# A change to a kernel

A Trainium2 kernel in raw Bass. Each change is traced through the code before it is run; then its result is given, and at the end why.

## The inputs

The reference program's inputs, by name, type and shape:

~~~text
L0_attn_x: float32 [1, 2048, 256]
L0_attn_q_a_w: float32 [682, 256]
L0_attn_q_a_ln: float32 [682]
L0_attn_q_b_w: float32 [2048, 682]
L0_attn_kv_a_w: float32 [96, 256]
L0_attn_kv_a_ln: float32 [32]
L0_attn_kv_b_w: float32 [3072, 32]
L0_attn_o_w: float32 [256, 2048]
L0_ffn_gate_w: float32 [256, 32]
L0_ffn_w_gate: float32 [32, 256, 176]
L0_ffn_w_up: float32 [32, 256, 176]
L0_ffn_w_down: float32 [32, 176, 256]
L0_ffn_sw_gate: float32 [256, 352]
L0_ffn_sw_up: float32 [256, 352]
L0_ffn_sw_down: float32 [352, 256]
L0_c: float32 [1, 256]
L0_wmod: float32 [256, 1536]
~~~

## The kernel

This version passes the check below. Parts that the changes do not touch are left out, as marked.

~~~python
from contextlib import ExitStack
import numpy as np
import concourse.bass as bass
from concourse import mybir
F32 = mybir.dt.float32
F32R = mybir.dt.float32r
F16 = mybir.dt.float16
I32 = mybir.dt.int32
U32 = mybir.dt.uint32
ALU = mybir.AluOpType
ACT = mybir.ActivationFunctionType
AX = mybir.AxisListType
ds = bass.ds
P = 128
S = 2048
D = 256
T = S // P
DK = D // P
H = 16
# ... lines 20 to 24 left out
KA = ROPE + C
# ... lines 26 to 31 left out
E = 32
TOPK = 6
GROUPS = 4
EPG = E // GROUPS
# ... lines 36 to 40 left out
SLOT_TILES = S * TOPK // P + E
STEPS_V = 4 * 4 + 2
MX = 2 * T
SCALE = float(1.0 / np.sqrt(np.float32(QK)))
# ... lines 45 to 47 left out
CP = 64
NB = 8
class Chain:
    def __init__(self, engine, semaphore):
        self.engine, self.semaphore, self.before, self.now = engine, semaphore, 0, 0
    def __call__(self, instruction):
        instruction.then_inc(self.semaphore, 1)
        self.now += 1
        self.engine.wait_ge(self.semaphore, self.before + self.now)
    def enter(self, i, each):
        self.start, self.each = self.before + self.now, each
        self.before, self.now = self.start + i * each, 0
    def leave(self, end, unit=1):
        assert self.now == self.each * unit, (self.now, self.each, unit)
        self.before, self.now = self.start + end * self.each, 0
def program(nc, a, out):
    top = ExitStack()
    with top:
        def sb(stack, name, cols, dt=F32, parts=P):
            return stack.enter_context(nc.sbuf_tensor(name, [parts, cols], dt))
        x = sb(top, "x", T * D)
        ident = sb(top, "ident", P)
        ones = sb(top, "ones", P)
# ... lines 71 to 76 stand in the diff
        with att:
            hT = sb(att, "hT", DK * S)
            weff = sb(att, "weff", DK * H * KA)
            c_hi = sb(att, "c_hi", T * CP, F16)
            c_lo = sb(att, "c_lo", T * CP, F16)
            cosq = sb(att, "cosq", S)
            sinq = sb(att, "sinq", S)
# ... lines 84 to 91 stand in the diff
        def sb(name, cols, dt=F32):
            return st.enter_context(nc.sbuf_tensor(name, [P, cols], dt))
        def pb(name, banks=1):
            return st.enter_context(nc.psum_tensor(name, [P, 512 * banks], F32))
        def sem(name):
            return st.enter_context(nc.semaphore(name))
# ... lines 98 to 107 left out
        wv = cbar[:, H * D:H * D + H * C]
# ... lines 109 to 116 left out
        rstd = sb("rstd", T)
# ... lines 118 to 141 left out
        var_ready = sem("var_ready")
# ... lines 143 to 165 left out
        block = st.enter_context(nc.Block())
        NLW = 9
        @block.sync
        def _(sp):
# ... lines 170 to 180 left out
            sp.dma_start(cosq[0:ROPE, :], a["cos"]).then_inc(ld_w, 16)
            sp.dma_start(sinq[0:ROPE, :], a["sin"]).then_inc(ld_w, 16)
# ... lines 183 to 198 left out
        def _(gp):
            step = Chain(gp, pool)
            step(gp.memset(ident[:, :], 0.0))
            step(gp.affine_select(out=ident[:, :], in_=ident[:, :], compare_op=ALU.not_equal, fill=1.0,
                                  base=0, pattern=[[-1, P]], channel_multiplier=1))
            step(gp.memset(ones[:, :], 1.0))
            step(gp.memset(k_hi[KA:KS, :].bitcast(F32), 1.0))
            step(gp.memset(k_lo[KA:KS, :].bitcast(F32), 0.0))
            step(gp.memset(fold[:, :], 0.0))
            step(gp.memset(caug[:, :], 0.0))
            step(gp.memset(caug[:, :].rearrange("p (t n) -> p t n", t=T)[:, :, C:C + 1], 1.0))
            step(gp.tensor_copy(fold[0:ROPE, :].rearrange("p (h n) -> p h n", h=H)[:, :, 0:ROPE],
                                ident[0:ROPE, 0:ROPE].rearrange("p (h n) -> p h n", h=1).to_broadcast([ROPE, H, ROPE])))
            gp.sem_inc(consts, 4)
        @block.scalar
        def _(act):
            act.wait_ge(ld_mod, 32)
            act.activation(ccol[:, DK:2 * DK], ccol[:, 0:DK], ACT.Exp, scale=-1.0).then_inc(exp_c, 1)
            act.wait_ge(var_ready, 1)
            act.activation(rstd[:, :], tmp16[:, 0:T], ACT.Sqrt).then_inc(rstd_ready, 1)
# ... lines 219 to 242 left out
            act.activation(rq[:, :], tmp16[:, 0:T], ACT.Sqrt).then_inc(roots_ready, 1)
            act.activation(rc[:, :], tmp16[:, T:2 * T], ACT.Sqrt).then_inc(roots_ready, 1)
            with act.Fori(0, H // 2) as trip_no:
                h = trip_no * 2
                for u in range(2):
                    act.wait_ge(a_mm, h + u + 3)
                    for r in range(RT):
                        n = P if r < RT - 1 else RL
                        src = pw[u][0:n, (r // 3) * 512 + (r % 3) * KA:(r // 3) * 512 + (r % 3 + 1) * KA]
                        last = act.activation(afold[0:n, ds((h + u) * KA + r * H * KA, KA)], src, ACT.Copy,
                                              scale=lnq[0:n, r:r + 1])
# ... lines 254 to 261 left out
        def _(v):
# ... lines 263 to 279 left out
            v.tensor_scalar(tmp16[:, 0:T], var, 1e-5, None, ALU.add).then_inc(var_ready, 1)
            for c in range(3):
                v.wait_ge(mod_mm, c + 1)
                v.tensor_copy(mod[:, c * 512:(c + 1) * 512], pw[c % 2][:, 0:512]).then_inc(mod_used, 1)
# ... lines 284 to 296 left out
            def norm(n, u):
# ... lines 298 to 302 left out
                v.tensor_tensor(hb, hb, mod[:, 0:D], ALU.add).then_inc(h_ready, 1)
# ... lines 304 to 320 left out
            v.tensor_scalar(tmp16[:, 0:T], tmp16[:, 0:T], 1.0 / QR, 1e-6, ALU.mult, ALU.add).then_inc(sums_ready, 1)
            v.tensor_scalar(tmp16[:, T:2 * T], s3[:, :, 2], 1.0 / C, 1e-6, ALU.mult, ALU.add).then_inc(sums_ready, 1)
# ... lines 323 to 327 left out
            with v.Fori(0, T // 4) as q:
# ... lines 329 to 347 left out
                v.tensor_tensor(k_lo[0:KA, ds(q * QC, QC)], kraw[0:KA, :],
                                k_hi[0:KA, ds(q * QC, QC)].bitcast(F32), ALU.subtract).then_inc(k_used, 1)
# ... lines 350 to 362 left out
            for g in range(T // 4):
# ... lines 364 to 367 left out
                v.tensor_copy(cosq[ROPE:KA, tok], pt[g % 2][ROPE:KA, :]).then_inc(rq_used, 1)
# ... lines 369 to 375 left out
        def _(pe):
# ... lines 377 to 439 left out
            for n in range(3 * DK):
                c, k = n // DK, n % DK
                if n < T // 4:
# ... lines 443 to 445 left out
                    pe.matmul(pt[n % 2][:, :], ones[:, :], (rot_a, rot_b)[n % 2][:, :], start=True,
# ... lines 447 to 456 left out
            for g in range(4):
                if g >= 2:
                    pe.wait_ge(ov_used, g - 1)
                for j in range(4):
                    h = 4 * g + j
# ... lines 462 to 468 stand in the diff
            return st.enter_context(nc.sbuf_tensor(name, [P, cols], dt))
        def pb(name, cols=QC):
            return st.enter_context(nc.psum_tensor(name, [P, cols], F32))
        def sem(name):
            return st.enter_context(nc.semaphore(name))
# ... lines 474 to 505 left out
        zeroed = sem("zeroed")
        vec = sem("vec")
        def plan(g, first=False, more=True, after=True):
            at = [[] for _ in range(12)]
            begin, end, done = {0: (2, 11, 0), 1: (1, 12, 9), 2: (0, 12, 20), 3: (0, 0, 32)}[g]
            if more:
                for slot in range(begin, end):
                    at[slot].append(("max", done + slot - begin))
            if g == 0 and not first:
# ... lines 515 to 525 left out
        block = st.enter_context(nc.Block())
        @block.sync
        def _(sp):
            rows = slots_dram.rearrange("(n p r) d -> n p (r d)", p=P, r=4)
# ... lines 530 to 536 stand in the diff
            gp.wait_ge(zero_rows, 1)
            for u in range(2):
                gp.memset(q_lo[u][KA:KS, :].bitcast(F32), 0.0).then_inc(zero_rows, 1)
                gp.wait_ge(zero_rows, u + 2)
            gp.memset(zeros[:, :], 0.0).then_inc(zero_rows, 1)
            with gp.Fori(0, H) as h:
                for s in range(STEPS):
                    n = h * STEPS + s
                    gp.wait_ge(p_ready, n + 3)
                    gp.wait_ge(o_mm, n + 1)
                    gp.tensor_tensor(prob_lo[s % NB][:, :], prob[s % 2][:, :], prob_hi[s % NB][:, :],
                                     ALU.subtract).then_inc(lo_ready, 1)
        @block.scalar
        def _(act):
            w3 = weff[:, :].rearrange("p (k n) -> p k n", k=DK)
            def copy_wq(h):
                act.copy(wq[:, :].rearrange("p (k n) -> p k n", k=DK), w3[:, :, ds(h * KA, KA)]).then_inc(wq_ready, 1)
            def head(h, more=True):
                for s in range(STEPS):
                    n = h * STEPS + s
                    act.wait_ge(s_mm, n + 1)
                    act.wait_ge(lo_ready, n + 1)
                    act.wait_ge(o_mm, n + 1)
                    act.activation(prob[s % 2][:, :], p_s[s % 2][:, :], ACT.Exp, bias=prob_scale[:, :],
                                   scale=SCALE)
                    act.activation(prob_hi[s % NB][:, :], p_s[s % 2][:, :], ACT.Exp, bias=prob_scale[:, :],
                                   scale=SCALE).then_inc(p_ready, 1)
                    if s == 9 and more:
                        act.wait_ge(x_mm, x_use(2 * h, ("project", 1)) + 1)
                        copy_wq(h + 1)
            act.preload_act_table(ACT.Exp)
            copy_wq(0)
            with act.Fori(0, H - 1) as h:
                head(h)
            head(H - 1, more=False)
        @block.vector
        def _(v):
            step = Chain(v, vec)
            def project(m, c, half, use):
# ... lines 576 to 581 left out
                v.tensor_tensor(rot[0:HALF, :], p_x[HALF:ROPE, :], sinq[HALF:ROPE, tok], ALU.mult).then_inc(x_used, 1)
# ... lines 583 to 650 left out
        def _(pe):
# ... lines 652 to 681 left out
            def scores(part, kt, m, half, rows_use):
                if part == 0:
                    if kt == 0:
                        pe.wait_ge(x_used, rows_use + 2)
                    pe.wait_ge(p_ready, 16 * m + kt + 1)
                keys = slice(kt * P, (kt + 1) * P)
                kk, qq = ((k_hi, q_hi), (k_hi, q_lo), (k_lo, q_hi))[part]
                for j in range(2):
                    last = pe.matmul(p_s[kt % 2][:, j * QC:(j + 1) * QC], kk[0:KS, keys],
                                     qq[half][0:KS, j * QC:(j + 1) * QC], start=(part == 0), stop=(part == 2))
                if part == 2:
                    last.then_inc(s_mm, 1)
# ... lines 694 to 704 left out
            def half_head(h, half, first=False, more=True, after=True):
                m = 2 * h + half
                for g in range(4):
                    at = plan(g, first, more, after)
                    for slot in range(12):
                        kt, part = 4 * g + 2 + slot // 3, slot % 3
# ... lines 711 to 735 left out
            for kt in range(2):
                for part in range(3):
                    scores(part, kt, 0, 0, 3)
            project(0, 0, 1, 4)
            half_head(0, 0, first=True)
            half_head(0, 1)
            with nc.Fori(1, H - 1, engines=[pe.engine], hint_back_edge=True) as h:
                half_head(h, 0)
                half_head(h, 1)
# ... lines 745 to 757 stand in the diff
            return st.enter_context(nc.sbuf_tensor(name, [parts, cols], dt))
        def pb(name):
            return st.enter_context(nc.psum_tensor(name, [P, 512], F32))
        def sem(name):
            return st.enter_context(nc.semaphore(name))
        U = 8
        UNITS = 2 * T
# ... lines 765 to 778 stand in the diff
        mv = sb("mv2", T * 2)
        rstd = sb("rstd2", T)
# ... lines 781 to 793 left out
        gmask = sb("gmask", T * GROUPS)
# ... lines 795 to 799 left out
        picked = sb("picked", E)
# ... lines 801 to 813 left out
        later = sb("later", TOPK)
# ... lines 815 to 821 left out
        bank = [pb(f"bank{n}") for n in range(8)]
        p_ct = p_g = bank[0:2]
        p_y = bank[2:4]
# ... lines 825 to 831 stand in the diff
        vec = sem("vec3")
        col_mm = sem("col_mm3")
# ... lines 834 to 838 left out
        var_ready = sem("var_ready3")
        root_ready = sem("root_ready3")
        h_ready = sem("h_ready3")
        t_mm = sem("t_mm3")
        t_ready = sem("t_ready3")
        l_mm = sem("l_mm3")
        sc_ready = sem("sc_ready3")
# ... lines 846 to 852 left out
        slots_ready = sem("slots_ready3")
# ... lines 854 to 871 left out
        y_mm = sem("y_mm4")
        y_ready = sem("y_ready")
# ... lines 874 to 894 stand in the diff
                e = sp.value_load(tile_expert[0:1, ds(i + u, 1)], min_val=0, max_val=E - 1)
                sp.wait_ge(y_mm, i + u + 1)
                sp.dma_start(w[u][:, :], a["experts"][ds(e, 1), :, :].rearrange("a p n -> (a p) n")).then_inc(w_ld[u], 16)
            def load_rows(i, u, first=False):
                r = sp.value_load(tile_row[0:1, ds(i + u, 1)], min_val=0, max_val=E * S)
                if not first:
                    sp.wait_ge(y_ready, i + u - U + 3)
                sp.dma_start(rows[u][:, :], slots_dram[ds(r, P), :]).then_inc(row_ld[u], 16)
            sp.wait_ge(tables, 2)
            for u in range(U):
                load_weights(0, u)
            sp.wait_ge(scattered, 16 * TOPK * T)
            for u in range(U):
                load_rows(0, u, first=True)
            with sp.Fori(1, SLOT_TILES // U) as trip_no:
                i = trip_no * U
                for u in range(U):
                    load_weights(i, u)
                    load_rows(i, u)
        @block.gpsimd
        def _(gp):
            step = Chain(gp, pool)
            step(gp.memset(ones[:, :], 1.0))
            step(gp.memset(gpad[:, :].rearrange("p (t n) -> p t n", t=T)[:, :, GROUPS:8], -1.0))
            step(gp.memset(gpad[:, :].rearrange("p (t n) -> p t n", t=T)[:, :, 8:PADG], 2.0))
            step(gp.memset(gkey[:, :], 2.0))
# ... lines 921 to 927 stand in the diff
            for n in range(2):
                down = ws[n][0:MH, WIN:WIN + WOUT].rearrange("p (k d) -> p k d", k=2)
                gate_b = mod[0:MH, 5 * D:6 * D].rearrange("p (k d) -> p k d", k=1).to_broadcast([MH, 2, D])
                gp.tensor_tensor(down, down, gate_b, ALU.mult).then_inc(folded, 1)
            for g, (first, last) in enumerate(GROUP):
                gp.wait_ge(slots_ready, g + 1)
                for t in range(first, last):
                    for j in range(TOPK):
                        gp.indirect_dma_start(
                            out=slots_dram[0:E * S, :],
                            out_offset=bass.IndirectOffsetOnAxis(ap=slot[:, t * 8 + j:t * 8 + j + 1], axis=0),
                            in_=hall[:, t * RW:(t + 1) * RW], in_offset=None).then_inc(scattered, 16)
            with gp.Fori(0, SLOT_TILES // U) as trip_no:
                for u in range(U):
                    gp.wait_ge(y_ready, trip_no * U + u + 3)
                    gp.sem_inc(issued, 1)
                    gp.indirect_dma_start(
                        out=ranked_dram, out_offset=bass.IndirectOffsetOnAxis(ap=dest[u][:, :], axis=0),
                        in_=y[u][:, :], in_offset=None).then_inc(ranked[u], 16)
            for s in ranked:
                gp.wait_ge(s, 16 * SLOT_TILES // U)
        @block.scalar
        def _(act):
# ... lines 951 to 955 left out
            def modulate(dst, src, done):
                for k in range(DK):
                    last = act.activation(dst[:, k * P:(k + 1) * P], src[:, k * P:(k + 1) * P], ACT.Identity,
                                          bias=mcol[:, DK + k:DK + k + 1], scale=mcol[:, k:k + 1])
                last.then_inc(done, 1)
# ... lines 961 to 977 stand in the diff
            act.preload_act_table(ACT.Silu)
            def shared_silu(n):
# ... lines 980 to 994 left out
            def copy_rows(n, u):
                act.wait_ge(r_mm, n + U + 1)
                act.wait_ge(g_mm, n + 1)
                modulate(rT[u % 2], p_r[u % 2], r_used)
# ... lines 999 to 1002 left out
            def copy_hidden(n, u):
                act.wait_ge(h_mm, n + 3)
                act.wait_ge(y_mm, n + U - 1)
# ... lines 1006 to 1015 stand in the diff
                copy_rows(n + 1, n + 1)
            with act.Fori(0, (SLOT_TILES - U) // U) as trip_no:
# ... lines 1018 to 1020 left out
            for u in range(U):
                trip(SLOT_TILES - U + u, u, U - 1 - u)
        @block.vector
        def _(v):
            step = Chain(v, vec)
            def token_tile(t):
                xt = x[:, t * D:(t + 1) * D]
                v.wait_ge(att_mm, t + 1)
                v.tensor_tensor(xt, p_y[t % 2][:, 0:D], xt, ALU.add).then_inc(x_used, 1)
                v.wait_ge(x_used, t + 1)
                step(v.bn_stats(stats[:, t * 6:(t + 1) * 6], xt))
                step(v.bn_aggr(mv[:, t * 2:(t + 1) * 2], stats[:, t * 6:(t + 1) * 6]))
                v.tensor_scalar(rstd[:, t:t + 1], mv[:, t * 2 + 1:t * 2 + 2], 1e-5, None, ALU.add).then_inc(var_ready, 1)
            def normalize(t):
                xt = x[:, t * D:(t + 1) * D]
                v.wait_ge(root_ready, t + 1)
                step(v.reciprocal(rstd[:, t:t + 1], rstd[:, t:t + 1]))
# ... lines 1038 to 1054 stand in the diff
                step(v.tensor_copy(t3(gkey, 8)[:, first:last, 0:2], t3(gtop, 8)[:, first:last, 0:2]))
                for t in tiles:
# ... lines 1057 to 1068 stand in the diff
                step(v.tensor_copy(t3(ekey, 8)[:, first:last, 0:TOPK], t3(etop, 8)[:, first:last, 0:TOPK]))
                for t in tiles:
                    done = v.match_replace(erep[:, t * PADE:(t + 1) * PADE], ekey[:, t * 8:(t + 1) * 8],
                                           epad[:, t * PADE:(t + 1) * PADE], -5.0)
                step(done)
# ... lines 1074 to 1083 stand in the diff
                v.wait_ge(pos_mm, g + 1)
                step(v.scalar_tensor_tensor(out=val[:, cols], in0=p_pos[:, cols], scalar=1.0, in1=chosen[:, cols],
                                            op0=ALU.add, op1=ALU.mult))
                for t in range(first, last):
                    done = v.max(vtop[:, t * 8:(t + 1) * 8], val[:, t * E:(t + 1) * E])
                step(done)
                top = t3(vtop, 8)[:, first:last, 0:TOPK]
                step(v.tensor_scalar(t3(hall, RW)[:, first:last, D + 1:RW], top, -1.0, None, ALU.add))
                v.tensor_scalar(t3(slot, 8)[:, first:last, 0:TOPK], top, -1.0, None, ALU.add).then_inc(slots_ready, 1)
            def tile_table():
                v.wait_ge(cnt_mm, 1)
                step(v.tensor_tensor(tmp[:, :].rearrange("p (e n) -> p e n", n=T),
                                     p_l[:, 0:E].rearrange("p (e n) -> p e n", n=1).to_broadcast([P, E, T]),
                                     limits[:, :].rearrange("p (e n) -> p e n", n=T), ALU.is_gt))
                step(v.tensor_reduce(ntiles[:, :], tmp[:, :].rearrange("p (e n) -> p e n", n=T), AX.X, ALU.add))
# ... lines 1099 to 1115 left out
                v.tensor_scalar(spread[:, P:2 * P], ident[:, :], tcol[:, 3:4], None, ALU.mult).then_inc(spread_ready, 1)
            def keep_table():
                v.wait_ge(spread_mm, 1)
                step(v.tensor_scalar(own_slot[:, :], p_l[:, 0:P], numbers[:, 0:1], None, ALU.add))
                v.tensor_copy(tile_row[0:1, :], p_l[0:1, 0:P]).then_inc(tables, 1)
                v.tensor_copy(tile_expert[0:1, :], p_l[0:1, P:2 * P]).then_inc(tables, 1)
            def weigh_tokens(j):
                if j < 0:
                    step(v.tensor_tensor(wn[:, :], sc[:, :], chosen[:, :], ALU.mult))
                    step(v.tensor_reduce(wsum[:, :], t3(wn), AX.X, ALU.add))
                    step(v.reciprocal(wsum[:, :], wsum[:, :]))
                    step(v.tensor_tensor(t3(wn), t3(wn), wsum[:, :].rearrange("p (t n) -> p t n", n=1).to_broadcast([P, T, E]),
                                         ALU.mult))
                    return
                step(v.tensor_tensor(t3(pick), t3(val), t3(vtop, 8)[:, :, j:j + 1].to_broadcast([P, T, E]), ALU.is_equal))
                step(v.tensor_tensor(pick[:, :], pick[:, :], wn[:, :], ALU.mult))
# ... lines 1132 to 1151 stand in the diff
                    v.wait_ge(sh_mm, n - 1)
                v.tensor_tensor(hid[n % 2][:, :], ex[n % 2][:, :], p_g[n % 2][:, M:2 * M], ALU.mult).then_inc(s_hid, 1)
            for n in range(2):
                shared_hid(n)
# ... lines 1156 to 1172 stand in the diff
                v.wait_ge(h_mm, n + 1)
                v.tensor_tensor(hid[u % 2][:, :], ex[u % 2][:, :], up, ALU.mult).then_inc(hid_ready, 1)
            def address(i, u, again):
# ... lines 1176 to 1179 left out
                step(v.tensor_reduce(count[:, 0:1], later[:, :], AX.X, ALU.add))
                step(v.scalar_tensor_tensor(out=count[:, 1:2], in0=count[:, 0:1], scalar=float(S), in1=rows[u][:, D:D + 1],
                                            op0=ALU.mult, op1=ALU.add))
                v.tensor_tensor(dest[u][:, :], count[:, 1:2], own[:, ds(i + u, 1)], ALU.max)
            def copy_routed(i, u):
                v.wait_ge(y_mm, i + u + U + 1)
                v.tensor_tensor(y[u][:, :], p_y[u % 2][:, 0:D], mod[:, 5 * D:6 * D], ALU.mult).then_inc(y_ready, 1)
            def routed_tiles(i, again=True, left=U + 2):
# ... lines 1188 to 1203 left out
        def _(pe):
# ... lines 1205 to 1211 left out
            def project(t):
# ... lines 1213 to 1215 left out
                for g in range(4):
                    last = pe.matmul(p_y[t % 2][:, 0:D], ctb[t % 2][:, g * P:(g + 1) * P], wov[:, g * D:(g + 1) * D],
                                     start=(g == 0), stop=(g == 3))
                last.then_inc(att_mm, 1)
            def turn_h(t):
# ... lines 1221 to 1223 left out
                for k in range(DK):
                    last = pe.transpose(p_t[t % 2][:, k * P:(k + 1) * P], hall[:, t * RW + k * P:t * RW + (k + 1) * P],
                                        ident[:, :])
                last.then_inc(t_mm, 1)
            def logits(t):
                pe.wait_ge(t_ready, t + 1)
                for k in range(DK):
                    last = pe.matmul(p_l[:, t * E:(t + 1) * E], h2T[:, t * D + k * P:t * D + (k + 1) * P],
                                     gate[:, k * E:(k + 1) * E], start=(k == 0), stop=(k == DK - 1))
                last.then_inc(l_mm, 1)
# ... lines 1234 to 1239 stand in the diff
                wide = lambda z, m: z.rearrange("p (t e) -> p t e", t=1).to_broadcast([P, m, E])
                pe.matmul(p_pos[:, first * E:last * E], lower[:, :], chosen[:, first * E:last * E], start=True, stop=False,
                          skip_group_check=True)
                for i in range(n - 1):
                    pe.matmul(p_pos[:, (first + i + 1) * E:last * E].rearrange("p (t e) -> p t e", e=E), ones[:, :],
# ... lines 1245 to 1256 stand in the diff
                pe.matmul(p_l[:, 0:2 * P], ones[:, :], spread[:, :], start=True, stop=True).then_inc(spread_mm, 1)
            for n, part in enumerate((4, 4, 3, 3)):
# ... lines 1259 to 1278 stand in the diff
            def shared_gate(n):
                t = n // 2
# ... lines 1281 to 1286 left out
            def shared_turn(n):
# ... lines 1288 to 1290 left out
                for k in range(2):
                    last = pe.transpose(p_h[n % 2][0:MH, k * P:(k + 1) * P], hid[n % 2][:, k * MH:(k + 1) * MH], ident[:, :])
# ... lines 1293 to 1302 left out
                last.then_inc(sd_mm, 1)
            pe.wait_ge(ld_ws, 32)
# ... lines 1305 to 1312 stand in the diff
                if n + 2 < UNITS:
# ... lines 1314 to 1319 stand in the diff
                pe.wait_ge(r_used, n + 1)
                for k in range(DK):
                    last = pe.transpose(p_r[u % 2][:, k * P:(k + 1) * P], rows[u % U][:, k * P:(k + 1) * P], ident[:, :])
                last.then_inc(r_mm, 1)
            def gate_up(n, u, ring):
                pe.wait_ge(r_used, n + 3)
                pe.wait_ge(w_ld[u % U], ring)
# ... lines 1327 to 1331 left out
            def turn_hidden(n, u):
                pe.wait_ge(hid_ready, n + 3)
                pe.wait_ge(h_used, n + 1)
                for k in range(2):
                    last = pe.transpose(p_h[u % 2][0:MH, k * P:(k + 1) * P], hid[u % 2][:, k * MH:(k + 1) * MH], ident[:, :])
# ... lines 1337 to 1342 left out
                                     w[u % U][0:MH, WIN + k * D:WIN + (k + 1) * D], start=(k == 0), stop=(k == 1))
                last.then_inc(y_mm, 1)
# ... lines 1345 to 1354 stand in the diff
            turn_rows(0, 0, 16)
            for n in range(2):
                gate_up(n, n, 16)
                turn_rows(n + 1, n + 1, 16)
            with pe.Fori(0, (SLOT_TILES - U) // U) as trip_no:
# ... lines 1360 to 1362 left out
            for u in range(U):
                trip(SLOT_TILES - U, u, 16 * (SLOT_TILES // U), U - 1 - u)
def combine(nc, x, weight, ranked_dram, out):
    st = ExitStack()
    with st:
        def sb(name, cols, dt=F32):
            return st.enter_context(nc.sbuf_tensor(name, [P, cols], dt))
        def sem(name):
            return st.enter_context(nc.semaphore(name))
# ... lines 1372 to 1398 stand in the diff
                    sum_j = v.scalar_tensor_tensor(out=xt, in0=got[t % B][:, j * D:(j + 1) * D],
# ... lines 1400 to 1406 stand in the diff
    given = {n: np.asarray(v) for n, v in inputs.items()}
    f32 = np.float32
# ... lines 1409 to 1417 left out
    angle = (inv[:, None] * np.arange(S, dtype=f32)[None, :]).astype(f32).astype(np.float64)
    cos, sin = np.cos(angle).astype(f32), np.sin(angle).astype(f32)
    sw_gate, sw_up, sw_down = (given[f"L0_ffn_sw_{n}"] for n in ("gate", "up", "down"))
# ... lines 1421 to 1461 left out
~~~

## The check

Each version is built for the chip and then run in the instruction-level simulator with its race detector on. The run must end, and the outputs must be finite and agree with the reference within bounds. A version can fail by a data race, a semaphore race, a deadlock, NaN or inf, wrong values, a read of memory that it has not written, or a refusal by the build. The simulator fills memory that was never written with NaN and refuses most reads of bytes that still belong to an earlier tile.

## Change 1, to the kernel above

~~~diff
--- before.py
+++ after.py
@@ -71,6 +71,8 @@
         mod = sb(top, "mod", 6 * D)
         wov = sb(top, "wov", 4 * D)
         cbar = sb(top, "cbar", T * HC)
+        sizes = {"gate": DK * E, "lower": P, "limits": E * T, "numbers": 1, "tokens": T, "own": SLOT_TILES, "regions": E}
+        routing = [sb(top, name, cols) for name, cols in sizes.items()]
         slots_dram = nc.dram_tensor("expert_rows", [E * S + 4 * P, RW], F32, kind="Internal").ap()
         ranked_dram = nc.dram_tensor("ranked_out", [SLOT_TILES * P + TOPK * S, D], F32, kind="Internal").ap()
         att = ExitStack()
@@ -84,8 +86,8 @@
             k_hi = sb(att, "k_hi", S, F32R)
             k_lo = sb(att, "k_lo", S, F32R)
             mods_and_weights(nc, a, x, ident, ones, mod, wov, hT, weff, c_hi, c_lo, cosq, sinq, k_hi, k_lo, cbar)
-            attention(nc, hT, weff, c_hi, c_lo, cosq, sinq, k_hi, k_lo, ident, slots_dram, cbar)
-        ffn(nc, a, x, ident, mod, wov, cbar, slots_dram, ranked_dram, out)
+            attention(nc, hT, weff, c_hi, c_lo, cosq, sinq, k_hi, k_lo, ident, a, routing, slots_dram, cbar)
+        ffn(nc, a, x, ident, mod, wov, cbar, routing, slots_dram, ranked_dram, out)
 def mods_and_weights(nc, a, x, ident, ones, mod, wov, hT, weff, c_hi, c_lo, cosq, sinq, k_hi, k_lo, cbar):
     st = ExitStack()
     with st:
@@ -462,7 +464,7 @@
                     last = pe.matmul(pk[g % 2][C * j:C * (j + 1), 0:D], wv[:, h * C:(h + 1) * C],
                                      woT[:, h * D:(h + 1) * D], start=True, stop=True)
                 last.then_inc(ov_mm, 1)
-def attention(nc, hT, weff, c_hi, c_lo, cosq, sinq, k_hi, k_lo, ident, slots_dram, cbar):
+def attention(nc, hT, weff, c_hi, c_lo, cosq, sinq, k_hi, k_lo, ident, a, routing, slots_dram, cbar):
     st = ExitStack()
     with st:
         def sb(name, cols, dt=F32):
@@ -530,7 +532,13 @@
             sp.wait_ge(zero_rows, 4)
             with sp.Fori(0, E * S // (4 * P) + 1) as n:
                 sp.dma_start(rows[ds(n, 1), :, :].rearrange("a p n -> (a p) n"), zeros[:, :]).then_inc(zeroed, 16)
-            sp.wait_ge(zeroed, 16 * (E * S // (4 * P) + 1))
+            gate, lower, limits, numbers, tokens, own, regions = routing
+            for k in range(DK):
+                sp.dma_start(gate[:, k * E:(k + 1) * E], a["gate"][k * P:(k + 1) * P, :]).then_inc(zeroed, 16)
+            for name, tensor in (("lower", lower), ("limits", limits), ("numbers", numbers), ("tokens", tokens), ("own", own),
+                                 ("regions", regions)):
+                sp.dma_start(tensor[:, :], a[name]).then_inc(zeroed, 16)
+            sp.wait_ge(zeroed, 16 * (E * S // (4 * P) + 1 + DK + 6))
         @block.gpsimd
         def _(gp):
             gp.memset(prob_scale[:, :], float(np.log(P_SCALE))).then_inc(zero_rows, 1)
@@ -745,13 +753,13 @@
             half_head(H - 1, 0, after=False)
             half_head(H - 1, 1, more=False, after=False)
             turn(2 * H - 1, 5 * 2 * H - 1)
-def ffn(nc, a, x, ident, mod, wov, cbar, slots_dram, ranked_dram, out):
+def ffn(nc, a, x, ident, mod, wov, cbar, routing, slots_dram, ranked_dram, out):
     outer = ExitStack()
     with outer:
         weight = outer.enter_context(nc.sbuf_tensor("weight", [P, T * 8], F32))
-        mixture(nc, a, x, ident, mod, wov, cbar, weight, slots_dram, ranked_dram)
+        mixture(nc, a, x, ident, mod, wov, cbar, routing, weight, slots_dram, ranked_dram)
         combine(nc, x, weight, ranked_dram, out)
-def mixture(nc, a, x, ident, mod, wov, cbar, weight, slots_dram, ranked_dram):
+def mixture(nc, a, x, ident, mod, wov, cbar, routing, weight, slots_dram, ranked_dram):
     st = ExitStack()
     with st:
         def sb(name, cols, dt=F32, parts=P):
@@ -765,14 +773,9 @@
         PADG = 16
         PADE = E + 8
         GROUP = ((0, 2), (2, 8), (8, 16))
-        gate = sb("gate", DK * E)
-        lower = sb("lower", P)
+        gate, lower, limits, numbers, tokens, own, regions = routing
         ones = sb("ones2", P)
-        limits = sb("limits", E * T)
-        numbers = sb("numbers", 1)
-        tokens = sb("tokens", T)
-        own = sb("own", SLOT_TILES)
-        chosen_before = sb("chosen_before", (len(GROUP) + 1) * E)
+        chosen_before = [regions] + [sb(f"chosen_before{n}", E) for n in range(len(GROUP))]
         ws = [sb("ws0", WIN + WOUT), sb("ws1", WIN + WOUT)]
         ctb = [sb("ctb0", HC), sb("ctb1", HC)]
         stats = sb("stats2", T * 6)
@@ -825,7 +828,6 @@
         p_t = p_h = bank[4:6]
         p_l, p_pos = bank[6], bank[7]
         p_r = bank[6:8]
-        ld = sem("ld3")
         ld_ws = sem("ld_ws3")
         pads = sem("pads3")
         pool = sem("pool3")
@@ -874,21 +876,13 @@
         issued = sem("issued")
         ranked = [sem(f"ranked{n}") for n in range(U)]
         block = st.enter_context(nc.Block())
-        NLD = 9
+        END = len(GROUP) - 1
         CREDIT = {r_mm: U, r_used: 2, g_mm: 2, hid_ready: 2, h_mm: 2, h_used: 2, y_mm: U, y_ready: 2}
         t3 = lambda z, n=E: z[:, :].rearrange("p (t n) -> p t n", n=n)
         @block.sync
         def _(sp):
             for s, n in CREDIT.items():
                 sp.sem_inc(s, n)
-            for k in range(DK):
-                sp.dma_start(gate[:, k * E:(k + 1) * E], a["gate"][k * P:(k + 1) * P, :]).then_inc(ld, 16)
-            sp.dma_start(tokens[:, :], a["tokens"]).then_inc(ld, 16)
-            sp.dma_start(lower[:, :], a["lower"]).then_inc(ld, 16)
-            sp.dma_start(chosen_before[:, 0:E], a["regions"]).then_inc(ld, 16)
-            sp.dma_start(limits[:, :], a["limits"]).then_inc(ld, 16)
-            sp.dma_start(numbers[:, :], a["numbers"]).then_inc(ld, 16)
-            sp.dma_start(own[:, :], a["own"]).then_inc(ld, 32)
             for n in range(2):
                 sp.dma_start(ws[n][:, :], a["experts"][E + n, :, :]).then_inc(ld_ws, 16)
             def load_weights(i, u):
@@ -921,7 +915,6 @@
             step(gp.memset(ekey[:, :], 2.0))
             gp.memset(epad[:, :].rearrange("p (t n) -> p t n", t=T)[:, :, E:PADE], 2.0).then_inc(pads, 1)
             gp.wait_ge(pads, 1)
-            gp.wait_ge(ld, 16 * NLD)
             gp.tensor_copy(t3(hall, RW)[:, :, D], tokens[:, :]).then_inc(pads, 1)
             gp.wait_ge(pads, 2)
             gp.wait_ge(ld_ws, 32)
@@ -961,17 +954,17 @@
             act.wait_ge(col_ready, 1)
             for t in range(2):
                 copy_turned(t)
-            for t in range(T + 1):
-                if t < T:
-                    act.wait_ge(var_ready, t + 1)
-                    act.activation(rstd[:, t:t + 1], rstd[:, t:t + 1], ACT.Sqrt).then_inc(root_ready, 1)
-                if t >= 1:
+            for t in range(T + 2):
+                if 1 <= t <= T:
                     act.wait_ge(t_mm, t)
                     modulate(h2T[:, (t - 1) * D:t * D], p_t[(t - 1) % 2], t_ready)
                 if t + 2 < T:
                     copy_turned(t + 2)
+                if t < T:
+                    act.wait_ge(var_ready, t + 1)
+                    act.activation(rstd[:, t:t + 1], rstd[:, t:t + 1], ACT.Sqrt).then_inc(root_ready, 1)
                 for g, (first, last) in enumerate(GROUP):
-                    if last == t:
+                    if last + 1 == t:
                         cols = slice(first * E, last * E)
                         act.wait_ge(l_mm, last)
                         act.activation(sc[:, cols], p_l[:, cols], ACT.Exp, scale=-1.0).then_inc(sc_ready, 1)
@@ -1006,10 +999,10 @@
                 act.copy(hidT[u % 2][:, :], p_h[u % 2][0:MH, 0:2 * P]).then_inc(h_used, 1)
             def trip(n, u, left=U):
                 copy_hidden(n, u)
+                if left >= 3:
+                    copy_rows(n + 3, u + 3)
                 if left >= 2:
                     silu_gate(n + 2, u + 2)
-                if left >= 3:
-                    copy_rows(n + 3, u + 3)
             copy_rows(0, 0)
             for n in range(2):
                 silu_gate(n, n)
@@ -1038,17 +1031,17 @@
                 v.tensor_scalar(hall[:, t * RW:t * RW + D], xt, mv[:, t * 2:t * 2 + 1], rstd[:, t:t + 1],
                                 ALU.subtract, ALU.mult).then_inc(h_ready, 1)
             by_group = lambda z, n: z.rearrange("p (t g n) -> p t g n", t=n, g=GROUPS)
-            def choose(g):
+            def scores(g):
                 first, last = GROUP[g]
                 n = last - first
-                tiles = range(first, last)
                 cols = slice(first * E, last * E)
-                four = slice(first * GROUPS, last * GROUPS)
-                wide = lambda z: z[:, four].rearrange("p (t g n) -> p t g n", t=n, n=1).to_broadcast([P, n, GROUPS, EPG])
                 v.wait_ge(sc_ready, g + 1)
                 step(v.tensor_scalar(sc[:, cols], sc[:, cols], 1.0, None, ALU.add))
                 step(v.reciprocal(sc[:, cols], sc[:, cols]))
                 step(v.tensor_reduce(t3(gpad, PADG)[:, first:last, 0:GROUPS], by_group(sc[:, cols], n), AX.X, ALU.max))
+            def best_groups(g):
+                first, last = GROUP[g]
+                tiles = range(first, last)
                 for t in tiles:
                     done = v.max(gtop[:, t * 8:(t + 1) * 8], gpad[:, t * PADG:t * PADG + 8])
                 step(done)
@@ -1057,12 +1050,21 @@
                     done = v.match_replace(grep[:, t * PADG:(t + 1) * PADG], gkey[:, t * 8:(t + 1) * 8],
                                            gpad[:, t * PADG:(t + 1) * PADG], -5.0)
                 step(done)
+            def inside_groups(g):
+                first, last = GROUP[g]
+                n = last - first
+                cols = slice(first * E, last * E)
+                four = slice(first * GROUPS, last * GROUPS)
+                wide = lambda z: z[:, four].rearrange("p (t g n) -> p t g n", t=n, n=1).to_broadcast([P, n, GROUPS, EPG])
                 step(v.tensor_scalar(t3(gmask, GROUPS)[:, first:last], t3(grep, PADG)[:, first:last, 0:GROUPS], -5.0, None,
                                      ALU.is_equal))
                 step(v.tensor_scalar(gpen[:, four], gmask[:, four], -1.0, None, ALU.add))
                 step(v.tensor_tensor(by_group(tmp[:, cols], n), by_group(sc[:, cols], n), wide(gmask), ALU.mult))
                 inside = t3(epad, PADE)[:, first:last, 0:E].rearrange("p t (g n) -> p t g n", g=GROUPS)
                 step(v.tensor_tensor(inside, by_group(tmp[:, cols], n), wide(gpen), ALU.add))
+            def best_experts(g):
+                first, last = GROUP[g]
+                tiles = range(first, last)
                 for t in tiles:
                     done = v.max(etop[:, t * 8:(t + 1) * 8], epad[:, t * PADE:t * PADE + E])
                 step(done)
@@ -1074,10 +1076,19 @@
                 v.tensor_scalar(t3(chosen)[:, first:last], t3(erep, PADE)[:, first:last, 0:E], -5.0, None,
                                 ALU.is_equal).then_inc(chosen_ready, 1)
                 v.wait_ge(chosen_ready, g + 1)
+            def count_group(g):
+                first, last = GROUP[g]
+                n = last - first
+                cols = slice(first * E, last * E)
                 step(v.tensor_reduce(picked[:, :], chosen[:, cols].rearrange("p (t e) -> p e t", t=n), AX.X, ALU.add))
-                v.tensor_tensor(chosen_before[:, (g + 1) * E:(g + 2) * E], chosen_before[:, g * E:(g + 1) * E], picked[:, :],
+                v.tensor_tensor(chosen_before[g + 1][:, :], chosen_before[g][:, :], picked[:, :],
                                 ALU.add).then_inc(before_ready, 1)
                 v.wait_ge(before_ready, g + 1)
+            def choose(g):
+                scores(g)
+                best_groups(g)
+                inside_groups(g)
+                best_experts(g)
             def place(g):
                 first, last = GROUP[g]
                 cols = slice(first * E, last * E)
@@ -1132,20 +1143,18 @@
                 step(v.tensor_reduce(t3(weight, 8)[:, :, j], t3(pick), AX.X, ALU.add))
             v.wait_ge(col_mm, 1)
             v.tensor_copy(mcol[:, :], p_y[0][:, :].rearrange("p (n c) -> p n c", n=4)[:, :, 0]).then_inc(col_ready, 1)
-            v.wait_ge(ld, 16 * NLD)
             v.wait_ge(pads, 1)
             for t in range(T + 1):
+                if t >= 1:
+                    normalize(t - 1)
                 if t < T:
                     token_tile(t)
-                if t >= 1:
-                    normalize(t - 1)
                 for g in range(len(GROUP) - 1):
                     if t == GROUP[g][1] + 1:
                         choose(g)
+                        count_group(g)
                     if t == GROUP[g][1] + 2:
                         place(g)
-            choose(len(GROUP) - 1)
-            place(len(GROUP) - 1)
             def shared_hid(n):
                 v.wait_ge(s_silued, n + 1)
                 if n >= 2:
@@ -1156,17 +1165,29 @@
             for n in range(UNITS):
                 if n + 2 < UNITS:
                     shared_hid(n + 2)
+                if n == 0:
+                    scores(END)
+                if n == 1:
+                    best_groups(END)
                 if n == 2:
+                    inside_groups(END)
+                if n == 3:
+                    best_experts(END)
+                if n == 4:
+                    count_group(END)
+                if n == 5:
+                    place(END)
+                if n == 7:
                     tile_table()
-                if n == 6:
+                if n == 10:
                     keep_table()
                 if n % 2 == 1:
                     t = n // 2
                     v.wait_ge(sd_mm, n + 1)
                     v.tensor_tensor(x[:, t * D:(t + 1) * D], p_y[t % 2][:, 0:D], x[:, t * D:(t + 1) * D],
                                     ALU.add).then_inc(s_added, 1)
-                if n % 3 == 0 and n >= 9 and n // 3 - 4 < TOPK:
-                    weigh_tokens(n // 3 - 4)
+                if n % 2 == 0 and 12 <= n < 12 + 2 * (TOPK + 1):
+                    weigh_tokens((n - 14) // 2)
             def silu(n, u):
                 up = p_g[u % 2][:, M:2 * M]
                 v.wait_ge(silued, n + 1)
@@ -1234,6 +1255,7 @@
             def positions(g):
                 first, last = GROUP[g]
                 n = last - first
+                pe.wait_ge(pads, 1)
                 pe.wait_ge(chosen_ready, g + 1)
                 if g:
                     pe.wait_ge(before_ready, g)
@@ -1245,12 +1267,12 @@
                               wide(chosen[:, (first + i) * E:(first + i + 1) * E], n - 1 - i), start=False, stop=False,
                               skip_group_check=True)
                 pe.matmul(p_pos[:, first * E:last * E].rearrange("p (t e) -> p t e", e=E), ones[:, :],
-                          wide(chosen_before[:, g * E:(g + 1) * E], n), start=False, stop=True,
+                          wide(chosen_before[g][:, :], n), start=False, stop=True,
                           skip_group_check=True).then_inc(pos_mm, 1)
             def count_chosen():
                 pe.wait_ge(before_ready, len(GROUP))
                 pe.wait_ge(sc_ready, len(GROUP))
-                pe.matmul(p_l[:, 0:E], ones[:, :], chosen_before[:, len(GROUP) * E:(len(GROUP) + 1) * E], start=True,
+                pe.matmul(p_l[:, 0:E], ones[:, :], chosen_before[len(GROUP)][:, :], start=True,
                           stop=True).then_inc(cnt_mm, 1)
             def spread_table():
                 pe.wait_ge(spread_ready, 1)
@@ -1259,20 +1281,18 @@
                 c = part * D + n % 2 * P
                 last = pe.transpose(p_y[0][:, n * P:(n + 1) * P], mod[:, c:c + P], ident[:, :])
             last.then_inc(col_mm, 1)
-            pe.wait_ge(ld, 16 * NLD)
-            pe.wait_ge(pads, 1)
             for t in range(2):
                 turn_att(t)
             pe.wait_ge(col_ready, 1)
-            for t in range(T + 1):
+            for t in range(T + 2):
                 if t < T:
                     project(t)
-                if t >= 1:
+                if t >= 2:
+                    logits(t - 2)
+                if 1 <= t <= T:
                     turn_h(t - 1)
                 if t + 2 < T:
                     turn_att(t + 2)
-                if t >= 1:
-                    logits(t - 1)
                 for g in range(len(GROUP) - 1):
                     if t == GROUP[g][1] + 2:
                         positions(g)
@@ -1305,8 +1325,6 @@
             pe.wait_ge(folded, 2)
             for n in range(2):
                 shared_gate(n)
-            positions(len(GROUP) - 1)
-            count_chosen()
             pe.wait_ge(x_used, T)
             for n in range(UNITS):
                 shared_turn(n)
@@ -1314,6 +1332,10 @@
                     shared_gate(n + 2)
                 shared_down(n)
                 if n == 4:
+                    positions(END)
+                if n == 5:
+                    count_chosen()
+                if n == 9:
                     spread_table()
             def turn_rows(n, u, ring):
                 pe.wait_ge(row_ld[u % U], ring)
@@ -1345,10 +1367,10 @@
             def trip(i, u, ring, left=U):
                 n = i + u
                 turn_hidden(n, u)
+                if left >= 3:
+                    turn_rows(n + 3, u + 3, ring + (16 if u + 3 >= U else 0))
                 if left >= 2:
                     gate_up(n + 2, u + 2, ring + (16 if u + 2 >= U else 0))
-                if left >= 3:
-                    turn_rows(n + 3, u + 3, ring + (16 if u + 3 >= U else 0))
                 down(n, u)
             pe.wait_ge(tables, 2)
             pe.wait_ge(s_added, T)
@@ -1372,27 +1394,38 @@
         B = 8
         got = [sb(f"got{n}", TOPK * D) for n in range(B)]
         loaded = [sem(f"loaded{n}") for n in range(B)]
-        done = sem("done5")
+        done = [sem(f"done5{n}") for n in range(B)]
         written = sem("written5")
         vec = sem("vec5")
+        pool = sem("pool5")
+        scaled = sem("scaled5")
+        ours = [t for t in range(T) if t % 8 not in (1, 4, 6)]
+        theirs = [t for t in range(T) if t % 8 in (1, 4, 6)]
         block = st.enter_context(nc.Block())
         @block.sync
         def _(sp):
             ranks = ranked_dram[SLOT_TILES * P:SLOT_TILES * P + TOPK * S, :].rearrange("(j t p) d -> t p j d", j=TOPK, p=P)
             for t in range(T):
                 if t >= B:
-                    sp.wait_ge(done, t - B + 1)
+                    sp.wait_ge(done[t % B], 1)
                 sp.dma_start(got[t % B][:, :].rearrange("p (j d) -> p j d", j=TOPK), ranks[t, :, :, :]).then_inc(loaded[t % B], 16)
         @block.scalar
         def _(act):
-            for t in range(T):
-                act.wait_ge(done, t + 1)
-                act.dma_start(out[t * P:(t + 1) * P, :], x[:, t * D:(t + 1) * D]).then_inc(written, 16)
+            for t in range(T + 2):
+                if t in theirs:
+                    act.wait_ge(loaded[t % B], 16 * (t // B + 1))
+                    for j in range(TOPK):
+                        part = got[t % B][:, j * D:(j + 1) * D]
+                        last = act.activation(part, part, ACT.Copy, scale=weight[:, t * 8 + j:t * 8 + j + 1])
+                    last.then_inc(scaled, 1)
+                if t >= 2:
+                    act.wait_ge(done[(t - 2) % B], (t - 2) // B + 1)
+                    act.dma_start(out[(t - 2) * P:(t - 1) * P, :], x[:, (t - 2) * D:(t - 1) * D]).then_inc(written, 16)
             act.wait_ge(written, 16 * T)
         @block.vector
         def _(v):
             step = Chain(v, vec)
-            for t in range(T):
+            for t in ours:
                 xt = x[:, t * D:(t + 1) * D]
                 v.wait_ge(loaded[t % B], 16 * (t // B + 1))
                 for j in range(TOPK):
@@ -1400,7 +1433,18 @@
                                                    scalar=weight[:, t * 8 + j:t * 8 + j + 1], in1=xt, op0=ALU.mult, op1=ALU.add)
                     if j < TOPK - 1:
                         step(sum_j)
-                sum_j.then_inc(done, 1)
+                sum_j.then_inc(done[t % B], 1)
+        @block.gpsimd
+        def _(gp):
+            step = Chain(gp, pool)
+            for n, t in enumerate(theirs):
+                g = got[t % B]
+                xt = x[:, t * D:(t + 1) * D]
+                gp.wait_ge(scaled, n + 1)
+                step(gp.tensor_tensor(g[:, 0:3 * D], g[:, 0:3 * D], g[:, 3 * D:6 * D], ALU.add))
+                step(gp.tensor_tensor(xt, xt, g[:, 0:D], ALU.add))
+                step(gp.tensor_tensor(xt, xt, g[:, D:2 * D], ALU.add))
+                gp.tensor_tensor(xt, xt, g[:, 2 * D:3 * D], ALU.add).then_inc(done[t % B], 1)
 def kernel(**inputs):
     import concourse.bacc as bacc
     from concourse.bass_utils import run_bass_kernel_spmd
~~~

### Trace

1. Hunks, in the diff's order.
 - `program`: seven routing tables move to `top`. Columns are 64+128+512+1+16+128+32 = 881, or 3524 bytes per partition.
 - `attention`: its sync queue loads those tables and counts them on `zeroed`.
 - `ffn`/`mixture`: `routing` is passed through, `chosen_before` becomes a list, and `ld` with its waits goes.
 - Scalar token loop: `T + 2` trips; modulate, copy, Sqrt, then Exp at `last + 1 == t`.
 - Scalar and tensor expert trips: row work comes before gate work.
 - Vector: `choose` is split, normalize precedes token_tile, and group 2 moves into the shared loop.
 - Tensor: `pads` wait moves into `positions`; logits lag by two; `positions(END)`, `count_chosen` and `spread_table` move to n = 4, 5, 9.
 - `combine`: per-slot `done`, and tiles 1, 4, 6 mod 8 go to scalar and gpsimd.

2. Space. The 3524 bytes now also live through the first two phases. Several allocations there are left out, so no total can be formed.

3. Table loads. Zeroing issues 32*2048/512 + 1 = 129 DMAs, then DK = 2 gate pieces and 6 tensors follow. The wait is 16*(129+2+6) = 2192, exactly 137 increments of 16. The Trainium skill says only the full count means all data landed, and this wait is the full count. The old `NLD = 9` against eight DMAs is explained by `own` incrementing by 32. The tables are therefore written before `mixture` starts, and `regions` is `chosen_before[0]`.

4. Does removing the early `pads` wait on the tensor engine expose `ones2`? The first uses are in `positions`, which now begins `pe.wait_ge(pads, 1)`. `pads` is incremented by the epad memset, issued after the chained `step(gp.memset(ones...))`. `count_chosen` and `spread_table` come later on the same queue. Closed.

5. Do the reordered token loops deadlock? Trip t = 3:
 - tensor: project(3), logits(1) (t_ready 2, from scalar trip 2), turn_h(2), turn_att(5);
 - vector: normalize(2) needs root_ready 3, from scalar trip 2; then token_tile(3), then choose(0);
 - scalar: modulate(2) needs t_mm 3, then copy_turned(5), Sqrt(3) needing var_ready 4, then Exp(0) needing l_mm 2.

 Each wait points at work issued earlier. At t = 17, scalar does only Exp(2) with l_mm 16, fed by logits(15) in tensor trip 17. No cycle is visible.

6. Is `p_l` (bank 6) still protected while Exp reads it? Group 0 is (0, 2). The Exp reads `p_l[:, 0:64]` in scalar trip 3, after `act.wait_ge(l_mm, last)` with last = 2, so logits(0) and logits(1) are complete. The next writer of the same bank is logits(2), into columns 64:96, on the same 128 partitions. Its only printed wait is `pe.wait_ge(t_ready, t + 1)`, that is t_ready 3.

7. Who raises t_ready to 3? modulate(2), with `last.then_inc(done, 1)`. Before the change, Exp(0) stood at the end of scalar trip 2 and modulate(2) in trip 3, so t_ready 3 implied that the Exp was over. After it, modulate(2) opens trip 3 and Exp(0) closes the same trip. t_ready 3 no longer says anything about the Exp.

8. Could something else in tensor trip 4 hold logits(2)? Before it stands only project(4), whose first lines are left out. It needs its turned tile, made by copy_turned(4) in scalar trip 2, and `p_y[0]`, emptied by token_tile(2). Even a stricter wait on token_tile(3) would precede Exp(0) without implying it. What Exp(0) produces is sc_ready 1, consumed by `scores(0)` on vector. That reaches the tensor engine through chosen_ready in `positions(0)`, later in trip 4 than logits(2). Vector's normalize(3), which turn_h(3) awaits, comes after choose(0), but turn_h(3) also follows logits(2). Nothing printed orders the two.

9. Is it harmless because the columns differ? The Trainium skill's PSUM page says a TensorE write and a ScalarE read in one bank and quadrant at the same time collide even at disjoint columns, and must be guarded by bank and quadrant. Both touch all four quadrants of bank 6, so disjoint columns do not help. Timing may keep them apart: scalar still has copy_turned(5), Sqrt(3) and a table switch to run, while logits(2) is two short matmuls. That is likelihood, not an order.

10. Group 1 repeats it: last = 8, Exp(1) in scalar trip 9 after modulate(8); logits(8) in tensor trip 10 waits only for t_ready 9. Group 2 is safe: no logits follow logits(15), and count_chosen, the next writer of bank 6, has `pe.wait_ge(sc_ready, len(GROUP))`.

11. Does `p_t` stay safe? turn_h(3) overwrites tile 1's bank in trip 4, after logits(2) on the same queue saw t_ready 3. Modulate(1) had ended. Closed.

12. Shared loop. positions(END) at tensor n = 4 needs chosen_ready 3 from vector n = 3. Vector there needs shared_gate(5), issued at tensor n = 3. count_chosen at n = 5 needs before_ready 3 from vector n = 4; place at vector 5 needs pos_mm 3 from tensor 4. tile_table at vector 7 uses cnt_mm from tensor 5, spread_table at tensor 9 uses vector 7, and keep_table at vector 10 uses tensor 9. weigh_tokens runs j = -1 at n = 12 to j = 5 at n = 24, after place. All are satisfiable.

13. Expert trips. copy_rows(n+3) waits r_mm n+12 and g_mm n+4; with credit 2, the latter is gate_up(n+1), the last reader of that `rT`. gate_up(n+2) waits r_used n+5, which is copy_rows(n+2). The swap holds, since turn_rows(n+3) needs only copy_rows(n+1).

14. `combine`. Slot 1 holds tiles 1 and 9, both gpsimd's, so each `done` has one incrementing engine. The sync queue reloads slot 1 for t = 9 after done[1] = 1, set by the last reader of the slot. Scalar scales tile 1 under loaded[1] = 16 and raises scaled to 1; gpsimd waits `scaled, n + 1` and chains its sums. The last store is t = 15 at trip 17, waiting done[7] = 2. The operands are SBUF only, legal for gpsimd. Closed.

15. Weighing. The single fault found is the lost order between the groups' Exp reads of bank 6 and the next tile's logits write, met first at group 0. It is certain as a missing order, but only possible as an actual overlap in time. The forecast is a PSUM bank conflict reported as a data race. Unseen wait lines and a checker that looks only at simultaneous access leave some room for a pass.

Verdict before the run: it fails with a data race (chance of passing: 36 in 100).

### Result

The version failed with a data race.

~~~text
PsumBankConflict: PSUM bank conflict (core 0): PE WRITE(bank6) and the earlier Activation READ(bank6) both use PSUM bank 6, partitions 0-31, and nothing orders them: the earlier instruction is Activation instruction #1243 and engine PE is only synchronized with Activation instructions through #1240.
Prior Instruction I-5790 : ACT Activation wait:S[l_mm3]>=2 out=[dt.float32@sc_set:[[512, 128], [1, 64]]] in=[dt.float32@bank6_set:[[512, 128], [1, 64]], 0, -1, 0] func=ActivationFunctionType.Exp  update:S[sc_ready3]++1
Current Instruction I-7441 :  PE Matmult wait:S[t_ready3]>=3 out=[dt.float32@bank6_set+64:[[512, 128], [1, 32]]] in=[dt.float32@gate_set:[[64, 128], [1, 32]], dt.float32@h2T_set+512:[[4096, 128], [1, 128]]] start_tensor_calc=True stop_tensor_calc=False tile_size=(128, 128) tile_position=(0, 0) 
~~~

## Trying a fix

Steps 6 to 8 found it: the Activation READ #1243 (l_mm3>=2, columns 0:64) is Exp(0), and the PE WRITE at bank6+64 under t_ready3>=3 is logits(2). Step 10 gives group 1. Each group's first later logits must wait for the preceding Exp's sc_ready.

~~~diff
--- before.py
+++ after.py
@@ -1248,4 +1248,7 @@
                 last.then_inc(t_mm, 1)
             def logits(t):
+                for g in range(1, len(GROUP)):
+                    if t == GROUP[g][0]:
+                        pe.wait_ge(sc_ready, g)
                 pe.wait_ge(t_ready, t + 1)
                 for k in range(DK):
~~~

logits(2) and logits(8) now wait for sc_ready 1 and 2, raised by Exp(0) and Exp(1) in scalar trips 3 and 9. Those need only l_mm 2 and 8, from tensor trips 3 and 9, plus var_ready from token_tile(3) and token_tile(9), so no cycle is visible. No space or count changes. The main risk is a second fault behind the first one, in the shared loop, the expert trips or combine, where some waits are left out. Chance of passing: 85 in 100.

The patched version passed the check.

The pass confirms that the missing order was what stopped the check; the patched version was not run on a chip. The wait cures the fault: it holds the tensor queue at logits(2) and logits(8) until the preceding Exp has finished. The forecast's "need only l_mm 2 and 8" omits `act.wait_ge(t_mm, t)`, met by turn_h(2) and turn_h(8) in the same tensor trips. It also omits copy_turned(5) and copy_turned(11), which stand ahead of those Exps on the scalar queue; their wait lines are left out, so the claim that no cycle exists rests on the run there. By the printed order, running the Exp ahead of modulate in the same trip would also mend it, but that was not run. No run tested the group 1 wait alone.

## Why change 1 failed

The deciding rule comes from the Trainium skill's PSUM page: engines must be kept apart by bank and quadrant, so disjoint columns still collide. In the passing kernel the Exp ran at `if last == t`, a scalar trip before the modulate that releases the next logits, and that queue order protected the bank. A chip is at risk too: an overlap raises an error and mostly gives wrong reads. Whether the two overlap in time on a chip was not run.

The trace in hindsight. Steps 6 to 9 decided it, and they hold.

One step is false. Step 13 says turn_rows(n+3) "needs only copy_rows(n+1)", but it also has `pe.wait_ge(row_ld[u % U], ring)`. The verdict does not depend on it.

The recounts hold: 881 columns and 3524 bytes, 137 increments to 2192, group 1's logits(8) on t_ready 9, and the credits in step 13.

Step 8 leaned on left-out lines of project for a bound, then showed that the bound could not matter. The result settles step 15's doubt: the checker objects to a missing order. The failing run reported only the first occurrence, not the one in step 10; the patched version orders it with sc_ready 2.

To carry over. When a loop is re-staggered so that a PSUM read moves behind the instruction whose semaphore used to vouch for it, check that the next writer of that bank and quadrant is still ordered after the read, by a wait on the read, on a later compute instruction or drain of the reading engine, or on something that itself waited for one of these, even when their columns differ.
